# A change to a kernel

A Trainium2 kernel in raw Bass. Each change is traced through the code before it is run; then its result is given, and at the end why.

## The inputs

From the reference program:

~~~python
kernel_name = 'mk_rec_standalone_d1_rec_r8_8d88cc'
_drawn_inputs = setup_inputs
def setup_inputs(seed: int=0):
    np.random.seed(seed)
    _w = jnp.asarray
    def _rec_inputs():
        import jax
        import jax.numpy as jnp
        _rk = jax.random.key(seed)
        r_x = -0.000125008 + 0.999885 * jax.random.normal(jax.random.fold_in(_rk, 1), (2048, 32, 64), jnp.float32)
        return r_x
    r_x = _rec_inputs()
    def _L0_rec_setup():
        import jax, jax.numpy as jnp
        import numpy as np
        B, N_FEAT, D = (2048, 32, 64)
        HID1, HID2, HOF = (1024, 512, 64)
        OUT = 1
        N_PAIRS = N_FEAT * (N_FEAT - 1) // 2
        EPS = 1e-05
        def _batchnorm(h, g, beta):
            m = jnp.mean(h, axis=0)
            v = jnp.var(h, axis=0)
            return g * (h - m) * jax.lax.rsqrt(v + EPS) + beta
        _IU, _JU = np.triu_indices(N_FEAT, k=1)
        key = jax.random.key(seed)
        ks = jax.random.split(key, 16)
        s = 0.02
        return {'x': jax.random.normal(ks[0], (B, N_FEAT, D), dtype=jnp.float32), 'W1': jax.random.normal(ks[1], (N_FEAT * D, HID1), dtype=jnp.float32) * s, 'b1': jnp.zeros((HID1,), jnp.float32), 'g1': jnp.ones((HID1,), jnp.float32), 'beta1': jnp.zeros((HID1,), jnp.float32), 'W2': jax.random.normal(ks[2], (HID1, HID2), dtype=jnp.float32) * s, 'b2': jnp.zeros((HID2,), jnp.float32), 'g2': jnp.ones((HID2,), jnp.float32), 'beta2': jnp.zeros((HID2,), jnp.float32), 'W3': jax.random.normal(ks[3], (HID2, HOF), dtype=jnp.float32) * s, 'b3': jnp.zeros((HOF,), jnp.float32), 'Wc': jax.random.normal(ks[4], (HOF + N_PAIRS, OUT), dtype=jnp.float32) * s, 'bc': jnp.zeros((OUT,), jnp.float32)}
    _L0_rec_all = _L0_rec_setup()
    _L0_rec_in = {k: v for k, v in _L0_rec_all.items() if k in ('W1', 'b1', 'g1', 'beta1', 'W2', 'b2', 'g2', 'beta2', 'W3', 'b3', 'Wc', 'bc')}
    del _L0_rec_all
    return {'r_x': r_x, 'L0_rec_W1': _L0_rec_in['W1'], 'L0_rec_b1': _L0_rec_in['b1'], 'L0_rec_g1': _L0_rec_in['g1'], 'L0_rec_beta1': _L0_rec_in['beta1'], 'L0_rec_W2': _L0_rec_in['W2'], 'L0_rec_b2': _L0_rec_in['b2'], 'L0_rec_g2': _L0_rec_in['g2'], 'L0_rec_beta2': _L0_rec_in['beta2'], 'L0_rec_W3': _L0_rec_in['W3'], 'L0_rec_b3': _L0_rec_in['b3'], 'L0_rec_Wc': _L0_rec_in['Wc'], 'L0_rec_bc': _L0_rec_in['bc']}
def setup_inputs(seed=0):
    import zlib
    import numpy as np
    out = dict(_drawn_inputs(seed))
    spreads = {'L0_rec_b1': (0.0, 2.0),
     'L0_rec_g1': (1.0, 0.6),
     'L0_rec_beta1': (0.0, 2.0),
     'L0_rec_b2': (0.0, 2.0),
     'L0_rec_g2': (1.0, 0.6),
     'L0_rec_beta2': (0.0, 0.8),
     'L0_rec_b3': (0.0, 2.0)}
    factors = {'L0_rec_W1': 2.777, 'L0_rec_W2': 2.77, 'L0_rec_W3': 2.716}
    for name, (base, spread) in spreads.items():
        noise = np.random.default_rng([zlib.crc32(name.encode()), seed]).standard_normal(out[name].shape)
        drawn = base * np.exp(spread * noise) if base else spread * noise
        out[name] = jnp.asarray(drawn.astype(out[name].dtype))
    for name, factor in factors.items():
        out[name] = (out[name] * factor).astype(out[name].dtype)
    return out
~~~

## The kernel

This version passes the check below.

~~~python
import concourse.bass as bass
from concourse import mybir
from contextlib import ExitStack
FP32 = mybir.dt.float32
FP32R = mybir.dt.float32r
ALU = mybir.AluOpType
ACT = mybir.ActivationFunctionType
AX = mybir.AxisListType
P = 128
B, NF, D = 2048, 32, 64
F = NF * D
H1, H2, HO = 1024, 512, 64
EPS = 1e-5
NT = 512
TILES = B // NT
KT = F // P
DK = P // NF
HALF = H1 // 2
MT = HALF // P
K2 = H1 // P
M2 = H2 // P
XT_SLOTS = 8
HL_SLOTS = 4
W_STAGE = 4
PROD = 2
BLKS = NT // 32
HB = NT // 2
HALVES = (slice(0, BLKS // 2), slice(BLKS // 2, BLKS))
V_B = TILES + 1
V_END = V_B + TILES
LAG = HL_SLOTS
WARM_UP = 22
HALF1_AT = 3 * KT // 4
C_AT = KT - 6
TURN_HALF = 3
TURNED_EARLY = KT // 2
def build(nc, x, W1, b1, g1, beta1, W2, b2, g2, beta2, W3, b3, Wc, bc, out):
    ctx = ExitStack()
    with ctx:
        def sb(name, shape, dt=FP32):
            return ctx.enter_context(nc.sbuf_tensor(name, shape, dt))
        def sem(name):
            return ctx.enter_context(nc.semaphore(name))
        w_hl = sb("w_hl", [P, KT, 2, HALF], FP32R)
        x_hl = sb("x_hl", [P, HL_SLOTS, 2, NT], FP32R)
        xT = sb("xT", [P, XT_SLOTS, NT])
        x_raw = sb("x_raw", [P, BLKS, NT])
        h1 = sb("h1", [P, K2, TILES, NT])
        sum_in = sb("sum_in", [P, TILES, NT])
        pair_prod = sb("pair_prod", [P, PROD, NT])
        h2 = x_raw[:, :, :].rearrange("p (m n) c -> p m n c", m=M2)
        c1w2 = x_raw[:, 0, :]
        w2_raw = x_raw[:, 1:1 + K2, :]
        setup = h1[:, K2 - 2, :, :]
        ident = setup[:, 0, 0:P]
        c_full = setup[:, 0, P:2 * P].rearrange("p (j e) -> p j e", e=DK)
        ones = sb("ones", [P, P])
        c_raw = sb("c_raw", [P, NF])
        c_mask = sb("c_mask", [P, DK])
        c_hl = sb("c_hl", [P, 2, P], FP32R)
        NPAR = 3 * K2 + 3 * M2
        par_rows = setup[0:NPAR, 1, 0:P]
        par = sb("par", [P, NPAR])
        b1_c, g1_c, be1_c = (par[:, i * K2:(i + 1) * K2] for i in range(3))
        b2_c, g2_c, be2_c = (par[:, 3 * K2 + i * M2:3 * K2 + (i + 1) * M2] for i in range(3))
        w3 = xT[:, 0, 0:M2 * HO].rearrange("p (m h) -> p m h", m=M2)
        w3p = xT[:, 1, 0:M2 * HO].rearrange("p (m h) -> p m h", m=M2)
        wc_b, b3_b, b3p = (xT[:, 2, i * HO:(i + 1) * HO] for i in range(3))
        y_sb = xT[0:1, XT_SLOTS - TILES:, :]
        bc_b = sb("bc_b", [P, 1])
        w3c = sb("w3c", [P, M2])
        gw = sb("gw", [P, M2])
        bw = sb("bw", [P, M2])
        warm = sb("warm", [P, 1])
        k3 = sb("k3", [P, 1])
        kc = sb("kc", [P, 1])
        st1 = sb("st1", [P, K2, TILES, 6])
        st2 = sb("st2", [P, M2, TILES, 6])
        mv1 = sb("mv1", [P, K2, 2])
        mv2 = sb("mv2", [P, M2, 2])
        ve = sb("ve", [P, K2])
        sd = sb("sd", [P, K2])
        r0 = sb("r0", [P, K2])
        nt = sb("nt", [P, K2])
        a1 = sb("a1", [P, K2])
        c1 = sb("c1", [P, K2])
        b2f = sb("b2f", [P, M2])
        v2 = sb("v2", [P, M2])
        s2 = sb("s2", [P, M2])
        s2s = sb("s2s", [P, 1])
        ps = [ctx.enter_context(nc.psum_tensor(f"ps{i}", [P, NT], FP32)) for i in range(8)]
        ps_par = ps[7][:, 0:NPAR]
        ps_c = ps[6][:, 0:P]
        ps_sum = ps[6][:, :]
        ps_b2 = ps[7][:, 64:64 + M2]
        ps_y = [ps[4 + n][0:1, :] for n in range(TILES)]
        ps_k = ps[0][0:1, 0:1]
        x_first = sem("x_first")
        x_loaded = sem("x_loaded")
        w_loaded = [sem(f"w_loaded{k}") for k in range(KT)]
        w2_loaded = sem("w2_loaded")
        c_loaded = sem("c_loaded")
        par_loaded = sem("par_loaded")
        l3_loaded = sem("l3_loaded")
        y_stored = sem("y_stored")
        pool_set = sem("pool_set")
        par_turned = sem("par_turned")
        par_ready = sem("par_ready")
        c_split = sem("c_split")
        c_built = sem("c_built")
        c_turned = sem("c_turned")
        x_plus = sem("x_plus")
        turned = sem("turned")
        x_hi = sem("x_hi")
        x_lo = sem("x_lo")
        w_hi = sem("w_hi")
        w_lo = sem("w_lo")
        pe_steps = sem("pe_steps")
        m_done = sem("m_done")
        prod_done = sem("prod_done")
        sum_done = sem("sum_done")
        h1_ready = sem("h1_ready")
        st1_done = sem("st1_done")
        ve_ready = sem("ve_ready")
        sd_ready = sem("sd_ready")
        a1_ready = sem("a1_ready")
        w2_hi = sem("w2_hi")
        w2_lo = sem("w2_lo")
        c1w2_added = sem("c1w2_added")
        h_hi = sem("h_hi")
        h_lo = sem("h_lo")
        pe_steps2 = sem("pe_steps2")
        b2_done = sem("b2_done")
        b2_ready = sem("b2_ready")
        m2_done = sem("m2_done")
        h2_ready = sem("h2_ready")
        h2_added = sem("h2_added")
        v2_ready = sem("v2_ready")
        s2_ready = sem("s2_ready")
        k_done = sem("k_done")
        kc_ready = sem("kc_ready")
        y_done = sem("y_done")
        y_ready = sem("y_ready")
        dve_chain = sem("dve_chain")
        x_v = x.rearrange("(n j g) i d -> n j g (i d)", n=TILES, j=32)
        w1_v = W1.rearrange("(i t e) n -> t i e n", t=KT, e=DK)
        VE = [K2 // 2, K2 // 2] + [1] * M2
        AT_W2 = list(range(TURNED_EARLY + 1, KT, 2))
        def turned_slot(many, k):
            if many and k >= XT_SLOTS:
                return h1[:, MT + (k - XT_SLOTS) // TILES, (k - XT_SLOTS) % TILES, :]
            return xT[:, k % XT_SLOTS, :]
        def w_stage(s, k):
            return h1[:, k // TILES, k % TILES, :] if s == 0 else h1[:, K2 - 2, k % W_STAGE, :]
        def load_x(eng, n, quarters, done, groups=slice(0, BLKS)):
            for q in quarters:
                eng.dma_start(x_raw[32 * q:32 * q + 32, groups, :],
                              x_v[n, :, groups, q * NT:(q + 1) * NT]).then_inc(done, 16)
        def reload_x(eng, v, n, quarters, done=x_loaded, groups=slice(0, BLKS)):
            eng.wait_ge(turned, v * KT)
            load_x(eng, n, quarters, done, groups)
        def row(tiles):
            return tiles.rearrange("p n c -> p (n c)")
        def by_rows(tile):
            return tile.rearrange("p (g j) -> p g j", j=32)
        block = ctx.enter_context(nc.Block())
        @block.sync
        def _(sp):
            def load_w1(s, k):
                if s:
                    sp.wait_ge(w_hi, KT + max(k - W_STAGE + 1, 0))
                    sp.wait_ge(w_lo, KT + max(k - W_STAGE + 1, 0))
                sp.dma_start(w_stage(s, k), w1_v[k, :, :, s * HALF:(s + 1) * HALF]).then_inc(w_loaded[k], 16)
            load_w1(0, 0)
            load_x(sp, 0, (0, 1), x_first, HALVES[0])
            for k in range(1, HALF1_AT):
                load_w1(0, k)
            load_x(sp, 0, (0, 1), x_loaded, HALVES[1])
            for k in range(HALF1_AT, KT):
                load_w1(0, k)
            for i, v in enumerate((b1, g1, beta1)):
                sp.dma_start(par_rows[i * K2:(i + 1) * K2, :],
                             v.rearrange("(m p) -> m p", p=P)).then_inc(par_loaded, 16)
            for i, v in enumerate((b2, g2, beta2)):
                sp.dma_start(par_rows[3 * K2 + i * M2:3 * K2 + (i + 1) * M2, :],
                             v.rearrange("(m p) -> m p", p=P)).then_inc(par_loaded, 16)
            sp.wait_ge(pool_set, 1)
            for i in range(NF - 1):
                at = HO + i * (2 * NF - i - 1) // 2
                src = Wc[at:at + NF - 1 - i, :].rearrange("a o -> o a").to_broadcast([DK, NF - 1 - i])
                sp.dma_start(c_raw[DK * i:DK * i + DK, i + 1:NF], src).then_inc(c_loaded, 16)
            reload_x(sp, 1, 1, (0, 1), x_first, HALVES[0])
            reload_x(sp, 2, 1, (0, 1), x_loaded, HALVES[1])
            with sp.Fori(2, TILES) as n:
                reload_x(sp, n + 1, n, (0, 1))
            reload_x(sp, V_B, 0, (0, 1))
            sp.wait_ge(c_split, 2)
            for k in range(KT):
                load_w1(1, k)
            with sp.Fori(1, TILES) as n:
                reload_x(sp, n + V_B, n, (0, 1))
            sp.wait_ge(turned, V_END * KT)
            sp.dma_start(w2_raw, W2.rearrange("(k p) n -> p k n", p=P)).then_inc(w2_loaded, 16)
            sp.wait_ge(x_lo, V_END * KT)
            sp.dma_start(w3, W3.rearrange("(m p) h -> p m h", p=P)).then_inc(l3_loaded, 16)
            sp.dma_start(wc_b, Wc[0:HO, :].rearrange("a o -> o a").to_broadcast([P, HO])).then_inc(l3_loaded, 16)
            sp.dma_start(b3_b, b3.rearrange("(o a) -> o a", o=1).to_broadcast([P, HO])).then_inc(l3_loaded, 16)
            sp.dma_start(bc_b[:, :], bc.rearrange("(o a) -> o a", o=1).to_broadcast([P, 1])).then_inc(l3_loaded, 16)
            sp.wait_ge(y_ready, TILES)
            sp.dma_start(out.rearrange("(o c) e -> o (c e)", o=1),
                         y_sb.rearrange("o n c -> o (n c)")).then_inc(y_stored, 16)
            sp.wait_ge(y_stored, 16)
        @block.gpsimd
        def _(pool):
            pool.memset(c_raw[:, :], 0.0).then_inc(pool_set, 1)
            pool.memset(ones[:, :], 1.0).then_inc(pool_set, 1)
            pool.memset(ident, 0.0).then_inc(pool_set, 1)
            pool.wait_ge(pool_set, 3)
            pool.affine_select(out=ident, in_=ident, compare_op=ALU.not_equal, fill=1.0, base=0,
                               pattern=[[-1, P]], channel_multiplier=1).then_inc(pool_set, 1)
            def lo_of_w1(s, k):
                pool.wait_ge(w_loaded[k], 16 * (s + 1))
                pool.wait_ge(w_hi, s * KT + k + 1)
                if s:
                    pool.wait_ge(pe_steps, (V_B - 1) * KT + k + 1)
                pool.tensor_tensor(w_hl[:, k, 1, :], w_stage(s, k),
                                   w_hl[:, k, 0, :].bitcast(FP32), ALU.subtract).then_inc(w_lo, 1)
            def x_plus_lo(v, k):
                pool.wait_ge(x_lo, v * KT + k + 1)
                pool.tensor_tensor(turned_slot(True, k), turned_slot(True, k),
                                   x_hl[:, k % HL_SLOTS, 1, :].bitcast(FP32), ALU.add).then_inc(x_plus, 1)
            for k in range(KT):
                lo_of_w1(0, k)
            with pool.Fori(1, TILES) as n:
                for k in range(KT):
                    x_plus_lo(n + 1, k)
            for k in range(KT):
                lo_of_w1(1, k)
                x_plus_lo(V_B, k)
        @block.scalar
        def _(act):
            load_x(act, 0, (2, 3), x_first, HALVES[0])
            act.wait_ge(pool_set, 2)
            act.copy(warm[:, :], ones[:, 0:1])
            def hi_of_w1(s, k):
                act.wait_ge(w_loaded[k], 16 * (s + 1))
                if s:
                    act.wait_ge(pe_steps, (V_B - 1) * KT + k + 1)
                act.copy(w_hl[:, k, 0, :], w_stage(s, k)).then_inc(w_hi, 1)
            def hi_of_x(v, k, many, cols=slice(0, NT), first=False):
                act.wait_ge(turned, v * KT + k + 1)
                if not (first and k < HL_SLOTS):
                    act.wait_ge(pe_steps, v * KT + k - HL_SLOTS + 1)
                act.copy(x_hl[:, k % HL_SLOTS, 0, cols], turned_slot(many, k)[:, cols]).then_inc(x_hi, 1)
            def relu1(s, v, n):
                if s:
                    act.wait_ge(prod_done, TILES * KT - LAG + 1)
                for m in range(MT):
                    if m < MT - 1:
                        act.wait_ge(m_done, (v - 2) * (MT - 1) + m + 1)
                    else:
                        act.wait_ge(pe_steps, v * KT)
                    act.activation(h1[:, s * MT + m, n, :], ps[m][:, :], ACT.Relu,
                                   bias=b1_c[:, s * MT + m:s * MT + m + 1]).then_inc(h1_ready, 1)
            def root(n):
                act.wait_ge(ve_ready, n + 1)
                act.activation(sd[:, 0:VE[n]], ve[:, 0:VE[n]], ACT.Sqrt).then_inc(sd_ready, 1)
            def hi_of_w2(k):
                act.wait_ge(a1_ready, 1 + k // (K2 // 2))
                act.wait_ge(w2_loaded, 16)
                act.wait_ge(pe_steps, (V_END - 1) * KT + k + 1)
                act.activation(w_hl[:, k, 0, :], w2_raw[:, k, :], ACT.Copy, scale=a1[:, k:k + 1]).then_inc(w2_hi, 1)
            def hi_of_h1(n, k, first):
                if first:
                    act.wait_ge(pe_steps, (V_END - 1) * KT + K2 + k + 1)
                    if k >= K2 // 2:
                        act.wait_ge(h1_ready, 2 * TILES * MT)
                else:
                    act.wait_ge(pe_steps2, (n - 1) * K2 + k + 1)
                act.copy(w_hl[:, K2 + k, 0, :], h1[:, k, n, :]).then_inc(h_hi, 1)
            def relu2(n):
                for m in range(M2):
                    if m < M2 - 1:
                        act.wait_ge(m2_done, n * (M2 - 1) + m + 1)
                    else:
                        act.wait_ge(pe_steps2, (n + 1) * K2)
                    act.activation(h2[:, m, n, :], ps[m][:, :], ACT.Relu, bias=b2f[:, m:m + 1]).then_inc(h2_ready, 1)
            def tile1(s, v, n, n_next):
                many = s == 0
                for k in range(KT):
                    if k == HL_SLOTS - 1:
                        relu1(s, v, n - 1)
                    hi_of_x(v, k, many)
                    if k == TURNED_EARLY + 1 and n_next is not None:
                        reload_x(act, v + 1, n_next, (2, 3))
                    if n_next is None and k == TURNED_EARLY:
                        root(0)
                    if n_next is None and k in AT_W2:
                        hi_of_w2(AT_W2.index(k))
            for k in range(KT):
                hi_of_w1(0, k)
                if k == TURNED_EARLY - 2:
                    load_x(act, 0, (2, 3), x_loaded, HALVES[1])
                hi_of_x(0, k, True, slice(0, HB), first=True)
                if k == HALF1_AT + 1:
                    reload_x(act, 1, 1, (2, 3), x_first, HALVES[0])
            for k in range(KT):
                hi_of_x(1, k, True, slice(HB, NT))
                if k == HL_SLOTS + 1:
                    reload_x(act, 2, 1, (2, 3), x_loaded, HALVES[1])
                if k == KT - 2:
                    act.wait_ge(c_built, 2)
                    act.copy(c_hl[:, 0, :], c_full[:, :, :].rearrange("p j e -> p (j e)")).then_inc(c_split, 1)
            act.wait_ge(par_ready, 1)
            act.wait_ge(w_lo, KT)
            with act.Fori(1, TILES - 1) as n:
                tile1(0, n + 1, n, n + 1)
            tile1(0, V_B - 1, TILES - 1, 0)
            for k in range(KT):
                if k == HL_SLOTS - 1:
                    relu1(0, V_B, TILES - 1)
                hi_of_w1(1, k)
                hi_of_x(V_B, k, True)
                if k == TURNED_EARLY + 1:
                    reload_x(act, V_B + 1, 1, (2, 3))
            act.wait_ge(w_lo, 2 * KT)
            with act.Fori(1, TILES - 1) as n:
                tile1(1, n + V_B, n, n + 1)
            tile1(1, V_END - 1, TILES - 1, None)
            for k in range(K2 // 2):
                hi_of_h1(0, k, True)
            relu1(1, V_END, TILES - 1)
            for k in range(K2 // 2, K2):
                hi_of_h1(0, k, True)
            root(1)
            for k in range(K2 // 2, K2):
                hi_of_w2(k)
            with act.Fori(1, TILES) as n:
                for k in range(K2):
                    if k == K2 - 1:
                        act.wait_ge(b2_ready, 1)
                        relu2(n - 1)
                    hi_of_h1(n, k, False)
            for m in range(M2):
                act.wait_ge(m2_done, (TILES - 1) * (M2 - 1) + m + 1)
                act.activation(h2[:, m, TILES - 1, :], ps[m][:, :], ACT.Relu, bias=b2f[:, m:m + 1]).then_inc(h2_ready, 1)
                root(2 + m)
            act.wait_ge(kc_ready, 1)
            for n in range(1, TILES, 2):
                act.wait_ge(y_done, n + 1)
                act.activation(y_sb[:, n, :].rearrange("o (j g) -> o g j", g=BLKS), by_rows(ps_y[n]), ACT.Identity,
                               bias=kc[0:1, 0:1]).then_inc(y_ready, 1)
        @block.tensor
        def _(pe):
            def three(acc, w_hi_ap, w_lo_ap, x_hi_ap, x_lo_ap, start, stop):
                pe.matmul(acc, w_hi_ap, x_hi_ap, start=start, stop=False)
                pe.matmul(acc, w_hi_ap, x_lo_ap, start=False, stop=False)
                return pe.matmul(acc, w_lo_ap, x_hi_ap, start=False, stop=stop)
            def tile1(s, v, pairs=None, cols=slice(0, NT), weights_new=False, reuse_banks=True, turn_c=False):
                for k in range(KT):
                    hi, lo = x_hl[:, k % HL_SLOTS, 0, cols], x_hl[:, k % HL_SLOTS, 1, cols]
                    pe.wait_ge(x_hi, v * KT + k + 1)
                    pe.wait_ge(x_lo, v * KT + k + 1)
                    if weights_new:
                        pe.wait_ge(w_hi, s * KT + k + 1)
                        pe.wait_ge(w_lo, s * KT + k + 1)
                    for m in range(MT):
                        if k == 0 and reuse_banks:
                            pe.wait_ge(h1_ready, (v - 2) * MT + m + 1)
                        wc = slice(m * P, (m + 1) * P)
                        mm = three(ps[m][:, cols], w_hl[:, k, 0, wc], w_hl[:, k, 1, wc], hi, lo, k == 0, k == KT - 1)
                        if k == KT - 1 and m < MT - 1 and cols.stop == NT:
                            mm.then_inc(m_done, 1)
                    if pairs is not None:
                        if not isinstance(pairs, int) or pairs or k >= 2:
                            pe.wait_ge(prod_done, pairs * KT + k - 1)
                        elif k == 0:
                            pe.wait_ge(c_split, 2)
                        pe.matmul(ps[4 + k % 2][:, :], c_hl[:, 0, :], hi, start=True, stop=False)
                        mm = pe.matmul(ps[4 + k % 2][:, :], c_hl[:, 1, :], hi, start=False, stop=True)
                    mm.then_inc(pe_steps, 1)
                    if turn_c and k == C_AT + 1:
                        pe.wait_ge(c_built, 1)
                        pe.transpose(ps_c, c_full[:, :, :].rearrange("p j e -> p (j e)"), ident).then_inc(c_turned, 1)
            pe.wait_ge(pool_set, 2)
            pe.wait_ge(w_loaded[0], 16)
            for _ in range(WARM_UP):
                pe.matmul(ps[7][:, 0:P], ones[:, :], ones[:, :], start=True, stop=True)
            tile1(0, 0, cols=slice(0, HB), weights_new=True, reuse_banks=False)
            pe.wait_ge(pool_set, 4)
            pe.wait_ge(par_loaded, 96)
            pe.transpose(ps_par, par_rows, ident[0:NPAR, 0:NPAR]).then_inc(par_turned, 1)
            tile1(0, 1, cols=slice(HB, NT), reuse_banks=False, turn_c=True)
            tile1(0, 2, pairs=0)
            with pe.Fori(2, TILES) as n:
                tile1(0, n + 1, pairs=n - 1)
            tile1(1, V_B, pairs=TILES - 1, weights_new=True)
            with pe.Fori(1, TILES) as n:
                tile1(1, n + V_B)
            def step2(n, k, first, m_from=0, m_to=M2):
                pe.wait_ge(h_hi, n * K2 + k + 1)
                pe.wait_ge(h_lo, n * K2 + k + 1)
                if first:
                    pe.wait_ge(w2_hi, k + 1)
                    pe.wait_ge(w2_lo, k + 1)
                for m in range(m_from, m_to):
                    if k == 0:
                        if first:
                            pe.wait_ge(h1_ready, (2 * TILES - 1) * MT + m + 1)
                        else:
                            pe.wait_ge(h2_ready, (n - 1) * M2 + m + 1)
                    cols = slice(m * P, (m + 1) * P)
                    mm = three(ps[m][:, :], w_hl[:, k, 0, cols], w_hl[:, k, 1, cols],
                               w_hl[:, K2 + k, 0, :], w_hl[:, K2 + k, 1, :], k == 0, k == K2 - 1)
                    if k == K2 - 1 and (m < M2 - 1 or m_from):
                        mm.then_inc(m2_done, 1)
                    elif m == M2 - 1 and not m_from:
                        mm.then_inc(pe_steps2, 1)
            for k in range(K2):
                step2(0, k, True)
                if k == K2 - 2:
                    pe.wait_ge(c1w2_added, K2)
                    for m in range(M2):
                        mm = pe.matmul(ps_b2[:, m:m + 1], c1w2[:, m * P:(m + 1) * P], ones[:, 0:1],
                                       start=True, stop=True)
                    mm.then_inc(b2_done, 1)
            with pe.Fori(1, TILES - 1) as n:
                for k in range(K2):
                    step2(n, k, False)
            for m in range(M2):
                for k in range(K2):
                    step2(TILES - 1, k, False, m, m + 1)
            for n in range(TILES):
                pe.wait_ge(h2_added, M2 - 2 + n + 1)
                pe.matmul(ps_y[n], ones[:, 0:1], sum_in[:, n, :], start=True, stop=False)
            pe.wait_ge(v2_ready, 1)
            for n in range(TILES):
                pe.matmul(ps_y[n], v2[:, M2 - 1:M2], h2[:, M2 - 1, n, :], start=False, stop=True).then_inc(y_done, 1)
                if n == 0:
                    pe.wait_ge(s2_ready, 1)
                    pe.matmul(ps_k, s2s[:, 0:1], ones[:, 0:1], start=True, stop=True).then_inc(k_done, 1)
        @block.vector
        def _(dve):
            chain = [0]
            def link(ins):
                chain[0] += 1
                ins.then_inc(dve_chain, 1)
                dve.wait_ge(dve_chain, chain[0])
            def build_c():
                dve.wait_ge(pool_set, 4)
                link(dve.tensor_reduce(c_mask[:, :], ident.rearrange("p (i e) -> p e i", e=DK), AX.X, ALU.max))
                dve.wait_ge(c_loaded, 16 * (NF - 1))
                for e in range(DK):
                    last = dve.tensor_scalar(c_full[:, :, e], c_raw[:, :], c_mask[:, e:e + 1], 0.5, ALU.mult, ALU.mult)
                last.then_inc(c_built, 1)
            def add_transpose_of_c():
                dve.wait_ge(c_turned, 1)
                c_rows = c_full[:, :, :].rearrange("p j e -> p (j e)")
                dve.tensor_tensor(c_rows, c_rows, ps_c, ALU.add).then_inc(c_built, 1)
                dve.wait_ge(c_split, 1)
                dve.tensor_tensor(c_hl[:, 1, :], c_full[:, :, :].rearrange("p j e -> p (j e)"),
                                  c_hl[:, 0, :].bitcast(FP32), ALU.subtract).then_inc(c_split, 1)
            def turn(v, k, many, half=None, reused=True, pairs_prev=None, new_halves=False):
                if k == 0:
                    if half == 0:
                        dve.wait_ge(x_first, 64)
                    else:
                        dve.wait_ge(x_loaded, v * 64)
                        if new_halves:
                            dve.wait_ge(x_first, 128)
                if not many and k >= XT_SLOTS:
                    dve.wait_ge(x_lo, v * KT + k - XT_SLOTS + 1)
                elif reused:
                    dve.wait_ge(x_lo, (v - 1) * KT + (k if many or pairs_prev is not None else k + XT_SLOTS) + 1)
                    if pairs_prev is not None:
                        dve.wait_ge(prod_done, pairs_prev * KT + k + 1)
                g = slice(0, BLKS) if half is None else slice(half * BLKS // 2, (half + 1) * BLKS // 2)
                cols = slice(g.start * 32, g.stop * 32)
                dve.transpose(turned_slot(many, k)[:, cols],
                              x_raw[:, g, :].rearrange("p b (i d) -> p b i d", d=D)[:, :, :, DK * k:DK * k + DK]
                              ).then_inc(turned, 1)
            def lo_of_x(v, k, many, cols, first, pairs=None, k_before=None):
                if pairs is not None:
                    dve.wait_ge(x_plus, pairs * KT + k_before + 1)
                dve.wait_ge(x_hi, v * KT + k + 1)
                if not (first and k < HL_SLOTS):
                    dve.wait_ge(pe_steps, v * KT + k - HL_SLOTS + 1)
                dve.tensor_tensor(x_hl[:, k % HL_SLOTS, 1, cols], turned_slot(many, k)[:, cols],
                                  x_hl[:, k % HL_SLOTS, 0, cols].bitcast(FP32), ALU.subtract).then_inc(x_lo, 1)
            def product(v, n, pairs, k):
                dve.wait_ge(pe_steps, v * KT + k + 1)
                if k > PROD or not (isinstance(pairs, int) and pairs == 0):
                    dve.wait_ge(sum_done, pairs * (KT - 1) + max(k - PROD, 0))
                dve.wait_ge(x_plus, pairs * KT + k + 1)
                dst = ps_sum if k == 0 else pair_prod[:, k % PROD, :]
                dve.tensor_tensor(dst, ps[4 + k % 2][:, :], turned_slot(True, k), ALU.mult).then_inc(prod_done, 1)
            def add_up(n, pairs, k):
                dve.wait_ge(prod_done, pairs * KT + k + 1)
                if k >= 2:
                    dve.wait_ge(sum_done, pairs * (KT - 1) + k - 1)
                dve.tensor_tensor(ps_sum if k < KT - 1 else sum_in[:, n, :], ps_sum, pair_prod[:, k % PROD, :],
                                  ALU.add).then_inc(sum_done, 1)
            def stats1(s, v, n, m):
                dve.wait_ge(h1_ready, (v - 2) * MT + m + 1)
                dve.bn_stats(st1[:, s * MT + m, n, :], h1[:, s * MT + m, n, :]).then_inc(st1_done, 1)
            def tile1(v, many, half=None, now=None, before=None, stats=None, many_next=True, last=False,
                      turned_before=1):
                cols = slice(0, NT) if half is None else slice(half * HB, (half + 1) * HB)
                for k in range(KT):
                    if k < LAG and before:
                        lo_of_x(v, k, many, cols, half == 0, before[1], KT + k - LAG)
                        product(v - 1, *before, KT + k - LAG)
                    elif k >= LAG and now:
                        lo_of_x(v, k, many, cols, half == 0, now[1], k - LAG)
                        if k == LAG and before:
                            add_up(*before, KT - 1)
                        product(v, *now, k - LAG)
                    else:
                        lo_of_x(v, k, many, cols, half == 0)
                        if k == LAG and before:
                            add_up(*before, KT - 1)
                    for kk in (2 * k + 1, 2 * k + 2):
                        if turned_before <= kk < KT and half != 1:
                            turn(v, kk, many, half, half is None, before and before[1])
                    if half == 0 and k >= HALF1_AT or half == 1:
                        at = (k - HALF1_AT if half == 0 else k + KT - HALF1_AT) * TURN_HALF
                        for kk in range(at, min(at + TURN_HALF, KT)):
                            turn(1, kk, True, 1, False)
                    if half == 1 and k >= KT - 3:
                        turn(v + 1, k - KT + 3, True, new_halves=True)
                    elif half is None and k == KT - 1 and not last:
                        turn(v + 1, 0, many_next, None, True, now and now[1])
                    if k < LAG and before:
                        add_up(*before, KT + k - LAG - 1)
                    if k >= LAG + 2 and now:
                        add_up(*now, k - LAG - 1)
                    if stats and HL_SLOTS <= k < HL_SLOTS + MT:
                        stats1(stats[0], v, stats[1], k - HL_SLOTS)
                    if half == 1 and k == KT // 2:
                        dve.wait_ge(par_turned, 1)
                        dve.tensor_copy(par[:, :], ps_par).then_inc(par_ready, 1)
                    if half == 1 and k == C_AT:
                        build_c()
                    if half == 1 and k == KT - 2:
                        add_transpose_of_c()
                    if last and k < MT:
                        aggregate1(k)
                    if last and k == TURNED_EARLY:
                        fold_scale(g1_c, be1_c, mv1, a1, c1, 0, MT, 0).then_inc(a1_ready, 1)
                    if last and k in AT_W2:
                        lo_of_w2(AT_W2.index(k))
                        add_c1w2(AT_W2.index(k))
            def aggregate1(m):
                dve.wait_ge(st1_done, (m // MT + 1) * TILES * MT)
                link(dve.bn_aggr(mv1[:, m, :], st1[:, m, :, :].rearrange("p t s -> p (t s)")))
            def fold_scale(g, be, mv, a, c, lo, hi, batch):
                w = hi - lo
                dve.tensor_scalar(ve[:, 0:w], mv[:, lo:hi, 1], EPS, None, ALU.add).then_inc(ve_ready, 1)
                dve.wait_ge(sd_ready, batch + 1)
                link(dve.reciprocal(r0[:, 0:w], sd[:, 0:w]))
                link(dve.tensor_tensor(nt[:, 0:w], r0[:, 0:w], r0[:, 0:w], ALU.mult))
                link(dve.tensor_tensor(nt[:, 0:w], nt[:, 0:w], ve[:, 0:w], ALU.mult))
                link(dve.tensor_scalar(nt[:, 0:w], nt[:, 0:w], -0.5, 1.5, ALU.mult, ALU.add))
                link(dve.tensor_tensor(nt[:, 0:w], nt[:, 0:w], r0[:, 0:w], ALU.mult))
                link(dve.tensor_tensor(a[:, lo:hi], nt[:, 0:w], g[:, lo:hi], ALU.mult))
                link(dve.tensor_tensor(nt[:, 0:w], mv[:, lo:hi, 0], a[:, lo:hi], ALU.mult))
                return dve.tensor_tensor(c[:, lo:hi], be[:, lo:hi], nt[:, 0:w], ALU.subtract)
            def lo_of_w2(k):
                dve.wait_ge(w2_hi, k + 1)
                dve.scalar_tensor_tensor(w_hl[:, k, 1, :], w2_raw[:, k, :], a1[:, k:k + 1],
                                         w_hl[:, k, 0, :].bitcast(FP32), ALU.mult, ALU.subtract).then_inc(w2_lo, 1)
            def add_c1w2(k):
                if k == 0:
                    ins = dve.tensor_scalar(c1w2, w2_raw[:, 0, :], c1[:, 0:1], None, ALU.mult)
                else:
                    dve.wait_ge(c1w2_added, k)
                    ins = dve.scalar_tensor_tensor(c1w2, w2_raw[:, k, :], c1[:, k:k + 1], c1w2, ALU.mult, ALU.add)
                ins.then_inc(c1w2_added, 1)
            def lo_of_h1(n, k):
                dve.wait_ge(h_hi, n * K2 + k + 1)
                dve.tensor_tensor(w_hl[:, K2 + k, 1, :], h1[:, k, n, :], w_hl[:, K2 + k, 0, :].bitcast(FP32),
                                  ALU.subtract).then_inc(h_lo, 1)
            turn(0, 0, True, 0, False)
            tile1(0, True, half=0)
            tile1(1, True, half=1)
            tile1(2, True, now=(1, 0), stats=(0, 0), turned_before=3)
            with dve.Fori(2, TILES) as n:
                tile1(n + 1, True, now=(n, n - 1), before=(n - 1, n - 2), stats=(0, n - 1))
            tile1(V_B, True, now=(0, TILES - 1), before=(TILES - 1, TILES - 2), stats=(0, TILES - 1), many_next=False)
            tile1(V_B + 1, False, before=(0, TILES - 1), stats=(1, 0), many_next=False)
            with dve.Fori(2, TILES - 1) as n:
                tile1(n + V_B, False, stats=(1, n - 1), many_next=False)
            tile1(V_END - 1, False, stats=(1, TILES - 2), last=True)
            for k in range(K2 // 2):
                lo_of_h1(0, k)
            for m in range(MT):
                stats1(1, V_END, TILES - 1, m)
            for m in range(MT, K2):
                aggregate1(m)
            fold_scale(g1_c, be1_c, mv1, a1, c1, MT, K2, 1).then_inc(a1_ready, 1)
            for k in range(K2 // 2, K2):
                lo_of_w2(k)
                lo_of_h1(0, k)
            for k in range(K2 // 2, K2):
                add_c1w2(k)
            dve.wait_ge(b2_done, 1)
            dve.tensor_tensor(b2f[:, :], ps_b2, b2_c, ALU.add).then_inc(b2_ready, 1)
            def stats2(n, m):
                dve.wait_ge(h2_ready, n * M2 + m + 1)
                return dve.bn_stats(st2[:, m, n, :], h2[:, m, n, :])
            with dve.Fori(1, TILES) as n:
                for k in range(K2 - 1):
                    lo_of_h1(n, k)
                for m in range(M2):
                    stats2(n - 1, m)
                lo_of_h1(n, K2 - 1)
            dve.wait_ge(l3_loaded, 64)
            wc_m = wc_b.rearrange("p (m h) -> p m h", m=1).to_broadcast([P, M2, HO])
            link(dve.tensor_tensor(w3p, w3, wc_m, ALU.mult))
            link(dve.tensor_reduce(w3c[:, :], w3p, AX.X, ALU.add))
            link(dve.tensor_tensor(b3p, b3_b, wc_b, ALU.mult))
            link(dve.tensor_reduce(k3[:, :], b3p, AX.X, ALU.add))
            link(dve.tensor_tensor(k3[:, :], k3[:, :], bc_b[:, :], ALU.add))
            link(dve.tensor_tensor(gw[:, :], g2_c, w3c[:, :], ALU.mult))
            link(dve.tensor_tensor(bw[:, :], be2_c, w3c[:, :], ALU.mult))
            for m in range(M2):
                link(stats2(TILES - 1, m))
                link(dve.bn_aggr(mv2[:, m, :], st2[:, m, :, :].rearrange("p t s -> p (t s)")))
                dve.tensor_scalar(ve[:, 0:1], mv2[:, m, 1:2], EPS, None, ALU.add).then_inc(ve_ready, 1)
                dve.wait_ge(sd_ready, 3 + m)
                link(dve.reciprocal(r0[:, 0:1], sd[:, 0:1]))
                link(dve.tensor_scalar(nt[:, 0:1], r0[:, 0:1], r0[:, 0:1], ve[:, 0:1], ALU.mult, ALU.mult))
                link(dve.tensor_scalar(nt[:, 0:1], nt[:, 0:1], -0.5, 1.5, ALU.mult, ALU.add))
                dve.tensor_scalar(v2[:, m:m + 1], nt[:, 0:1], r0[:, 0:1], gw[:, m:m + 1], ALU.mult,
                                  ALU.mult).then_inc(v2_ready if m == M2 - 1 else dve_chain, 1)
                if m == M2 - 1:
                    dve.wait_ge(v2_ready, 1)
                else:
                    chain[0] += 1
                    dve.wait_ge(dve_chain, chain[0])
                    for at in [slice(0, TILES)] if m < M2 - 2 else [slice(n, n + 1) for n in range(TILES)]:
                        if m and at.start == 0:
                            dve.wait_ge(h2_added, m)
                        dve.scalar_tensor_tensor(row(sum_in[:, at, :]), row(h2[:, m, at, :]), v2[:, m:m + 1],
                                                 row(sum_in[:, at, :]), ALU.mult, ALU.add).then_inc(h2_added, 1)
                link(dve.tensor_scalar(s2[:, m:m + 1], mv2[:, m, 0:1], v2[:, m:m + 1], bw[:, m:m + 1],
                                       ALU.mult, ALU.subtract))
            dve.tensor_reduce(s2s[:, :], s2[:, :], AX.X, ALU.add).then_inc(s2_ready, 1)
            dve.wait_ge(k_done, 1)
            dve.tensor_tensor(kc[0:1, :], k3[0:1, :], ps_k, ALU.subtract).then_inc(kc_ready, 1)
            dve.wait_ge(kc_ready, 1)
            for n in range(0, TILES, 2):
                dve.wait_ge(y_done, n + 1)
                dve.tensor_scalar(y_sb[:, n, :].rearrange("o (j g) -> o g j", g=BLKS), by_rows(ps_y[n]), kc[0:1, 0:1],
                                  None, ALU.add).then_inc(y_ready, 1)
_INS = ['r_x', 'L0_rec_W1', 'L0_rec_b1', 'L0_rec_g1', 'L0_rec_beta1', 'L0_rec_W2', 'L0_rec_b2', 'L0_rec_g2',
        'L0_rec_beta2', 'L0_rec_W3', 'L0_rec_b3', 'L0_rec_Wc', 'L0_rec_bc']
_OUTS = [((B, 1), 'float32')]
def kernel(**inputs):
    import numpy as _np
    import concourse.bacc as _bacc
    from concourse import mybir as _mybir
    from concourse.bass_utils import run_bass_kernel_spmd as _run
    nc = _bacc.Bacc("TRN2", target_bir_lowering=False, num_devices=1)
    arrays, args = {}, []
    for name in _INS:
        a = _np.ascontiguousarray(inputs[name])
        arrays[f"in_{name}_dram"] = a
        args.append(nc.dram_tensor(f"in_{name}_dram", a.shape, _mybir.dt.from_np(a.dtype), kind="ExternalInput").ap())
    for i, (shape, dtype) in enumerate(_OUTS):
        dt = _mybir.dt.from_np(_np.dtype(dtype))
        args.append(nc.dram_tensor(f"out_{i}_dram", shape, dt, kind="ExternalOutput").ap())
    build(nc, *args)
    r = _run(nc, [arrays], core_ids=[0])
    got = tuple(r.results[0][f"out_{i}_dram"] for i in range(len(_OUTS)))
    return got[0]
~~~

## The check

Each version is built for the chip and then run in the instruction-level simulator with its race detector on. The run must end, and the outputs must be finite and agree with the reference within bounds. A version can fail by a data race, a semaphore race, a deadlock, NaN or inf, wrong values, a read of memory that it has not written, or a refusal by the build. The simulator fills memory that was never written with NaN and refuses most reads of bytes that still belong to an earlier tile.

## Change 1, to the kernel above

~~~diff
--- before.py
+++ after.py
@@ -34,6 +34,7 @@
 C_AT = KT - 6
 TURN_HALF = 3
 TURNED_EARLY = KT // 2
+QUAD = P // TILES
 def build(nc, x, W1, b1, g1, beta1, W2, b2, g2, beta2, W3, b3, Wc, bc, out):
     ctx = ExitStack()
     with ctx:
@@ -66,7 +67,7 @@
         w3 = xT[:, 0, 0:M2 * HO].rearrange("p (m h) -> p m h", m=M2)
         w3p = xT[:, 1, 0:M2 * HO].rearrange("p (m h) -> p m h", m=M2)
         wc_b, b3_b, b3p = (xT[:, 2, i * HO:(i + 1) * HO] for i in range(3))
-        y_sb = xT[0:1, XT_SLOTS - TILES:, :]
+        y_sb = xT[:, XT_SLOTS - 1, :]
         bc_b = sb("bc_b", [P, 1])
         w3c = sb("w3c", [P, M2])
         gw = sb("gw", [P, M2])
@@ -86,6 +87,7 @@
         c1 = sb("c1", [P, K2])
         b2f = sb("b2f", [P, M2])
         v2 = sb("v2", [P, M2])
+        v2_wide = sb("v2_wide", [P, QUAD])
         s2 = sb("s2", [P, M2])
         s2s = sb("s2s", [P, 1])
         ps = [ctx.enter_context(nc.psum_tensor(f"ps{i}", [P, NT], FP32)) for i in range(8)]
@@ -93,8 +95,8 @@
         ps_c = ps[6][:, 0:P]
         ps_sum = ps[6][:, :]
         ps_b2 = ps[7][:, 64:64 + M2]
-        ps_y = [ps[4 + n][0:1, :] for n in range(TILES)]
-        ps_k = ps[0][0:1, 0:1]
+        ps_y = [ps[4][QUAD * n:QUAD * n + QUAD, :] for n in range(TILES)]
+        ps_k = ps[0][:, 0:1]
         x_first = sem("x_first")
         x_loaded = sem("x_loaded")
         w_loaded = [sem(f"w_loaded{k}") for k in range(KT)]
@@ -206,9 +208,8 @@
             sp.dma_start(wc_b, Wc[0:HO, :].rearrange("a o -> o a").to_broadcast([P, HO])).then_inc(l3_loaded, 16)
             sp.dma_start(b3_b, b3.rearrange("(o a) -> o a", o=1).to_broadcast([P, HO])).then_inc(l3_loaded, 16)
             sp.dma_start(bc_b[:, :], bc.rearrange("(o a) -> o a", o=1).to_broadcast([P, 1])).then_inc(l3_loaded, 16)
-            sp.wait_ge(y_ready, TILES)
-            sp.dma_start(out.rearrange("(o c) e -> o (c e)", o=1),
-                         y_sb.rearrange("o n c -> o (n c)")).then_inc(y_stored, 16)
+            sp.wait_ge(y_ready, len(HALVES))
+            sp.dma_start(out.rearrange("(n c) e -> n (c e)", n=TILES), y_sb[0:P:QUAD, :]).then_inc(y_stored, 16)
             sp.wait_ge(y_stored, 16)
         @block.gpsimd
         def _(pool):
@@ -346,10 +347,9 @@
                 act.activation(h2[:, m, TILES - 1, :], ps[m][:, :], ACT.Relu, bias=b2f[:, m:m + 1]).then_inc(h2_ready, 1)
                 root(2 + m)
             act.wait_ge(kc_ready, 1)
-            for n in range(1, TILES, 2):
-                act.wait_ge(y_done, n + 1)
-                act.activation(y_sb[:, n, :].rearrange("o (j g) -> o g j", g=BLKS), by_rows(ps_y[n]), ACT.Identity,
-                               bias=kc[0:1, 0:1]).then_inc(y_ready, 1)
+            act.wait_ge(y_done, 1)
+            act.activation(y_sb.rearrange("p (j g) -> p g j", g=BLKS)[:, HALVES[1], :],
+                           by_rows(ps[4][:, :])[:, HALVES[1], :], ACT.Identity, bias=kc[:, 0:1]).then_inc(y_ready, 1)
         @block.tensor
         def _(pe):
             def three(acc, w_hi_ap, w_lo_ap, x_hi_ap, x_lo_ap, start, stop):
@@ -432,13 +432,13 @@
                     step2(TILES - 1, k, False, m, m + 1)
             for n in range(TILES):
                 pe.wait_ge(h2_added, M2 - 2 + n + 1)
-                pe.matmul(ps_y[n], ones[:, 0:1], sum_in[:, n, :], start=True, stop=False)
+                pe.matmul(ps_y[n], ones[:, 0:QUAD], sum_in[:, n, :], start=True, stop=False)
             pe.wait_ge(v2_ready, 1)
             for n in range(TILES):
-                pe.matmul(ps_y[n], v2[:, M2 - 1:M2], h2[:, M2 - 1, n, :], start=False, stop=True).then_inc(y_done, 1)
-                if n == 0:
-                    pe.wait_ge(s2_ready, 1)
-                    pe.matmul(ps_k, s2s[:, 0:1], ones[:, 0:1], start=True, stop=True).then_inc(k_done, 1)
+                mm = pe.matmul(ps_y[n], v2_wide[:, :], h2[:, M2 - 1, n, :], start=False, stop=True)
+            mm.then_inc(y_done, 1)
+            pe.wait_ge(s2_ready, 1)
+            pe.matmul(ps_k, ones[:, :], s2s[:, 0:1], start=True, stop=True).then_inc(k_done, 1)
         @block.vector
         def _(dve):
             chain = [0]
@@ -631,28 +631,27 @@
                 link(dve.reciprocal(r0[:, 0:1], sd[:, 0:1]))
                 link(dve.tensor_scalar(nt[:, 0:1], r0[:, 0:1], r0[:, 0:1], ve[:, 0:1], ALU.mult, ALU.mult))
                 link(dve.tensor_scalar(nt[:, 0:1], nt[:, 0:1], -0.5, 1.5, ALU.mult, ALU.add))
-                dve.tensor_scalar(v2[:, m:m + 1], nt[:, 0:1], r0[:, 0:1], gw[:, m:m + 1], ALU.mult,
-                                  ALU.mult).then_inc(v2_ready if m == M2 - 1 else dve_chain, 1)
                 if m == M2 - 1:
+                    dve.tensor_scalar(v2_wide[:, :], nt[:, 0:1].to_broadcast([P, QUAD]), r0[:, 0:1], gw[:, m:m + 1],
+                                      ALU.mult, ALU.mult).then_inc(v2_ready, 1)
                     dve.wait_ge(v2_ready, 1)
                 else:
-                    chain[0] += 1
-                    dve.wait_ge(dve_chain, chain[0])
+                    link(dve.tensor_scalar(v2[:, m:m + 1], nt[:, 0:1], r0[:, 0:1], gw[:, m:m + 1], ALU.mult, ALU.mult))
                     for at in [slice(0, TILES)] if m < M2 - 2 else [slice(n, n + 1) for n in range(TILES)]:
                         if m and at.start == 0:
                             dve.wait_ge(h2_added, m)
                         dve.scalar_tensor_tensor(row(sum_in[:, at, :]), row(h2[:, m, at, :]), v2[:, m:m + 1],
                                                  row(sum_in[:, at, :]), ALU.mult, ALU.add).then_inc(h2_added, 1)
-                link(dve.tensor_scalar(s2[:, m:m + 1], mv2[:, m, 0:1], v2[:, m:m + 1], bw[:, m:m + 1],
+                v2_m = v2_wide[:, 0:1] if m == M2 - 1 else v2[:, m:m + 1]
+                link(dve.tensor_scalar(s2[:, m:m + 1], mv2[:, m, 0:1], v2_m, bw[:, m:m + 1],
                                        ALU.mult, ALU.subtract))
             dve.tensor_reduce(s2s[:, :], s2[:, :], AX.X, ALU.add).then_inc(s2_ready, 1)
             dve.wait_ge(k_done, 1)
-            dve.tensor_tensor(kc[0:1, :], k3[0:1, :], ps_k, ALU.subtract).then_inc(kc_ready, 1)
+            dve.tensor_tensor(kc[:, :], k3[:, :], ps_k, ALU.subtract).then_inc(kc_ready, 1)
             dve.wait_ge(kc_ready, 1)
-            for n in range(0, TILES, 2):
-                dve.wait_ge(y_done, n + 1)
-                dve.tensor_scalar(y_sb[:, n, :].rearrange("o (j g) -> o g j", g=BLKS), by_rows(ps_y[n]), kc[0:1, 0:1],
-                                  None, ALU.add).then_inc(y_ready, 1)
+            dve.wait_ge(y_done, 1)
+            dve.tensor_scalar(y_sb.rearrange("p (j g) -> p g j", g=BLKS)[:, HALVES[0], :],
+                              by_rows(ps[4][:, :])[:, HALVES[0], :], kc[:, 0:1], None, ALU.add).then_inc(y_ready, 1)
 _INS = ['r_x', 'L0_rec_W1', 'L0_rec_b1', 'L0_rec_g1', 'L0_rec_beta1', 'L0_rec_W2', 'L0_rec_b2', 'L0_rec_g2',
         'L0_rec_beta2', 'L0_rec_W3', 'L0_rec_b3', 'L0_rec_Wc', 'L0_rec_bc']
 _OUTS = [((B, 1), 'float32')]
~~~

### Trace

1. The diff in order.
- `QUAD = P // TILES` = 32.
- `y_sb` goes from `xT[0:1, 4:, :]` to `xT[:, 7, :]`, [128, 512].
- New `v2_wide` [128, 32].
- `ps_y[n]` goes from row 0 of banks 4..7 to partitions 32n..32n+31 of `ps[4]`. `ps_k` becomes [128, 1] of `ps[0]`.
- SP: `y_ready` threshold 4 becomes 2, and the store reads `y_sb[0:P:QUAD, :]`.
- ACT: one activation over `HALVES[1]` of `ps[4]`, after `kc_ready` 1 and `y_done` 1.
- PE: 32-column stationaries, one `y_done` increment, and `ps_k` from `ones` and `s2s`.
- DVE: the last v2 goes to `v2_wide`, `kc` is on all partitions, and one `tensor_scalar` covers `HALVES[0]` of `ps[4]`.

2. SBUF space, per partition in bytes. The large tensors are w_hl 65536, x_hl 16384, xT 16384, x_raw 32768, h1 65536, sum_in 8192 and pair_prod 4096, in all 208896. The small ones are ones 512, c_raw 128, c_mask 16, c_hl 1024, par 144, bc_b/warm/k3/kc 16, w3c/gw/bw 48, st1 768, st2 384, mv1 64, mv2 32, six K2-wide ones 192, b2f/v2/s2 48 and s2s 4, in all 3380. The total is 212276, and with `v2_wide` 212404. The usable space is about 208 KiB. Rounding each small tensor up to 32 bytes adds 268, giving 212672, which still fits.

3. Does anything still read the unwritten column 3 of `v2`? The loop writes `v2[:, m:m+1]` for m = 0, 1, 2. Readers are the `scalar_tensor_tensor` for m < 3 and s2 through `v2_m`, which is `v2_wide[:, 0:1]` at m = 3. PE reads `v2_wide` after `pe.wait_ge(v2_ready, 1)`. DVE waits for `v2_ready` itself before the s2 read. Column 3 has no reader left.

4. Is the `v2_wide` write legal and right? The input `nt[:, 0:1].to_broadcast([P, QUAD])` is a step-0 free read, with two fp32 pointer scalars, all in SBUF. Each of 32 columns gets nt*r0*gw[3]. `nt` was finished by the preceding `link`. At m = 0..2 `link` does the same increment of `chain` that the removed lines did, so chain values agree.

5. The matmuls. `ones[:, 0:32]` with `sum_in[:, n, :]` gives [32, 512], one 2 KiB bank. Output partitions start at 0, 32, 64 and 96, legal column tiles. For n = 0 the wait is `h2_added` 3, for n = 3 it is 6. Increments are 1 (m=0), 1 (m=1), 4 (m=2), total 6. Could the `start=True` of n = 1 destroy the open group n = 0? The Trainium skill's PSUM page says groups in different quadrants of one bank are independent, and a start clears only written quadrants. Each group owns exactly one quadrant, so the later `start=False` matmuls add onto their own sums. All use 128 contraction rows, so there are no different row tiles.

6. Earlier users of bank 4 are the pair products. DVE reads them in `product`, long before its `h2_added` increments, which PE waits for. The overwrite is ordered.

7. `ps_k`: `ones[:, :]` [128,128] against `s2s` [128,1] puts the sum of s2s on all 128 partitions. It writes bank 0 after `s2_ready`; DVE reaches that only after the last statistics, which waited for `h2_ready` 16, so ACT's Relu read of `ps[0]` is finished. `kc` needs `k3` on all partitions: `wc_b`, `b3_b` and `bc_b` are all loaded broadcast to P, and k3 is reduced over [P]. One PSUM input in the `tensor_tensor`. Legal.

8. Semaphores. `y_done`: one increment, both waits ask for 1. PE completes matmuls in program order, so that increment covers all four quadrants. PE then waits `s2_ready`, which DVE reaches without any PE wait in between; DVE waits `k_done`, then `kc_ready`. There is no cycle. `y_ready` gets one increment from ACT and one from DVE, and SP asks for 2, the full sum.

9. Layout. `by_rows` makes column g*32+j into [g, j]; the destination is j*16+g. DVE writes g = 0..7, ACT g = 8..15: for j = 0 bytes 0..31 and 32..63, for j = 31 elements 496..503 and 504..511. These are disjoint. The DRAM order `(n j g)` matches c = j*16+g. Old data in xT slot 7 was read by ACT (`hi_of_x`, awaited through `x_hi`) and by DVE in order before `kc_ready`. No overlap is left unordered in SBUF.

10. The store: `y_sb[0:P:QUAD, :]` is 4 rows, partitions 0, 32, 64, 96, stepped through dim 0, against `out` as [4, 512]. The partition step is in the leading dim, the place from which the DMA takes it. Each row is one contiguous 2 KiB run.

11. Who holds bank 4 at the end? ACT runs `act.wait_ge(kc_ready, 1)`, `act.wait_ge(y_done, 1)`, then reads `by_rows(ps[4][:, :])[:, HALVES[1], :]`: columns 256..511, partitions 0..127. DVE runs `dve.wait_ge(kc_ready, 1)`, `dve.wait_ge(y_done, 1)`, then reads columns 0..255 of the same partitions. Both are released by the same event, DVE's `kc_ready` increment, as `y_done` came earlier (PE issues it before `k_done`). Does any line put one after the other? ACT's only later increment is `y_ready`, and DVE does not wait for it; DVE's is `y_ready` too, awaited only by SP. Nothing orders them. Each streams 256 elements per partition, so the spans overlap by hundreds of cycles.

12. Does the column split save them? The skill's PSUM page states that any two engines on one bank and quadrant at once collide, ScalarE read against VectorE read included and disjoint columns included, and that readers then mostly get wrong data. Before the change, ACT took banks 5 and 7 and DVE banks 4 and 6, so the engines never met; `ps_y` in one bank removed that. All four quadrants are shared here.

13. Weighing. The arithmetic, spaces, counters, accumulation groups and layout hold up. The one fault is the unordered ACT and DVE read of `ps[4]`, met on practically every schedule, since one semaphore releases both. The remaining doubt is whether the detector reports two reads; the check names PSUM bank conflicts among its races. The forecast is a data race by bank conflict on `ps[4]`.

Verdict before the run: it fails with a data race (chance of passing: 27 in 100).

### Result

The version failed with a data race.

~~~text
PsumBankConflict: PSUM bank conflict (core 0): DVE READ(ps4) and the earlier Activation READ(ps4) both use PSUM bank 4, partitions 0-31, and nothing orders them: the earlier instruction is Activation instruction #293 and engine DVE is only synchronized with Activation instructions through #292.
Prior Instruction I-1352 : ACT Activation wait:S[y_done]>=1 out=[dt.float32@xT_set+3592:[[4096, 128], [1, 8], [16, 32]]] in=[dt.float32@ps4_set+256:[[512, 128], [1, 256]], dt.float32@kc_set:[[1, 128], [1, 1]], 1, 0] func=ActivationFunctionType.Identity  update:S[y_ready]++1
Current Instruction I-5262 : DVE TensorScalarPtr wait:S[y_done]>=1 out=[dt.float32@xT_set+3584:[[4096, 128], [1, 8], [16, 32]]] in=[dt.float32@ps4_set:[[512, 128], [1, 256]], dt.float32@kc_set:[[1, 128], [1, 1]]] op0=AluOpType.add reverse0=False op1=AluOpType.bypass reverse1=False apply_transpose=False is_tensor_scalar_addr=False is_scalar_tensor_tensor=False is_tensor_tensor_scan=False negate_second_output=False  update:S[y_ready]++1
~~~

## Trying a fix

Step 11 found this: ACT instruction #293 reads `ps4_set+256` and the DVE `TensorScalarPtr` reads `ps4_set`, both over bank 4, partitions 0-31, with `y_done` >= 1 as their printed waits. Splitting by quadrants instead of columns separates them and keeps both engines in use.

~~~diff
--- before.py
+++ after.py
@@ -349,6 +349,6 @@
             act.wait_ge(kc_ready, 1)
             act.wait_ge(y_done, 1)
-            act.activation(y_sb.rearrange("p (j g) -> p g j", g=BLKS)[:, HALVES[1], :],
-                           by_rows(ps[4][:, :])[:, HALVES[1], :], ACT.Identity, bias=kc[:, 0:1]).then_inc(y_ready, 1)
+            act.activation(y_sb[P // 2:P, :].rearrange("p (j g) -> p g j", g=BLKS),
+                           by_rows(ps[4][P // 2:P, :]), ACT.Identity, bias=kc[P // 2:P, 0:1]).then_inc(y_ready, 1)
         @block.tensor
         def _(pe):
@@ -651,6 +651,6 @@
             dve.wait_ge(kc_ready, 1)
             dve.wait_ge(y_done, 1)
-            dve.tensor_scalar(y_sb.rearrange("p (j g) -> p g j", g=BLKS)[:, HALVES[0], :],
-                              by_rows(ps[4][:, :])[:, HALVES[0], :], kc[:, 0:1], None, ALU.add).then_inc(y_ready, 1)
+            dve.tensor_scalar(y_sb[0:P // 2, :].rearrange("p (j g) -> p g j", g=BLKS),
+                              by_rows(ps[4][0:P // 2, :]), kc[0:P // 2, 0:1], None, ALU.add).then_inc(y_ready, 1)
 _INS = ['r_x', 'L0_rec_W1', 'L0_rec_b1', 'L0_rec_g1', 'L0_rec_beta1', 'L0_rec_W2', 'L0_rec_b2', 'L0_rec_g2',
         'L0_rec_beta2', 'L0_rec_W3', 'L0_rec_b3', 'L0_rec_Wc', 'L0_rec_bc']
~~~

DVE now reads partitions 0 to 63 and ACT 64 to 127, so no quadrant of bank 4 is shared. All 512 columns are covered on each row, and `y_ready` still reaches 2. The sliced operands start at partitions 0 and 64 in input, output and scalar alike. The remaining risk is the store that steps 32 partitions in `y_sb[0:P:QUAD, :]`, which the failed run never reached. That risk is small. Chance of passing: 90 in 100.

The patched version passed the check.

The run confirms that the detector accepts the two reads once they share no quadrant of bank 4, and that the stepped store and the values pass; the patched version was not run on a chip. The patch cures the fault. ACT and DVE may still overlap and no wait was added. It gives up only the change's split by `HALVES` columns.

## Why change 1 failed

The deciding rule is on the Trainium skill's PSUM page: two engines may not use one bank and quadrant at once, two reads and disjoint columns included. Before the change the separate banks of `ps_y` protected these lines, since in these lines no bank was read by both ACT and DVE. The page measured ScalarE-read with VectorE-read collisions on trn2, with error 1004 and mostly wrong data, so a chip would be harmed when the reads overlap. This kernel was not run there.

The trace in hindsight. The forecast was right. Steps 11 and 12 decided it: the first found the two reads unordered, the second supplied the bank and quadrant rule. The recount agrees: 208896 + 3380 + 128 = 212404 bytes, and `h2_added` reaches 1 + 1 + 4 = 6. One clause of step 13 is false: the printed check lists a data race among the failures but does not name PSUM bank conflicts. The result settles the doubt there: the detector does report two reads. The simulator pass of the patched version shows the spaces, counts and layout of steps 2 to 10 to be acceptable to the checker, with the store, the single `y_done` increment and the two `y_ready` increments of step 8 unchanged. The exception is the column split of the writes in step 9, which that version replaces by a split over partitions 0 to 63 and 64 to 127.

To carry over. When outputs that lay in separate PSUM banks are packed into one and the evacuation is split between ScalarE and VectorE, check that a semaphore orders the two engines' accesses or that they use different quadrants. Disjoint columns and read-only access do not separate them within a bank and quadrant.
